# A change to a kernel

A Trainium2 kernel in raw Bass. Each change is traced through the code before it is run; then its result is given, and at the end why.

## The kernel

This version passes the check below. Parts that the changes do not touch are left out, as marked.

~~~python
from contextlib import ExitStack
from concourse import mybir
F32 = mybir.dt.float32
F32R = mybir.dt.float32r
ALU = mybir.AluOpType
ACT = mybir.ActivationFunctionType
AX = mybir.AxisListType
NP = 8
TOK = 512
EPS = 1e-5
TWO_PI = 6.283185307179586
CONST = {}
def const_columns():
    at = 0
# ... lines 15 to 20 left out
class Passed:
    def __init__(self, e):
        self.e = e
        self.at = {}
    def wait_ge(self, sem, count):
        if count > self.at.get(sem.name, 0):
            self.e.wait_ge(sem, count)
            self.at[sem.name] = count
# ... lines 29 to 52 stand in the diff
def f32(ap):
    return ap.bitcast(F32)
def mm(e, o, l, r, start, stop):
    return e.matmul(o, l, r, start=start, stop=stop, skip_group_check=True)
# ... lines 57 to 60 left out
def dma(e, o, i, sem):
    e.dma_start(o, i).then_inc(sem, 16)
class Mem:
    def __init__(self, nc, ctx, a, out):
        self.nc, self.ctx, self.a, self.out = nc, ctx, a, out
        self.PP = [ctx.enter_context(nc.psum_tensor(f"ps{i}", [128, 2, 512], F32)) for i in range(4)]
        self.P = [self.PP[i // 2][:, i % 2, :] for i in range(8)]
        self.C = self.sbt(ctx, "C", [128, NCONST])
        self.X1 = self.sbt(ctx, "X1", [128, 32, 256])
        self.nhalf = self.sbt(ctx, "nhalf", [128, 16])
        self.gcol = self.sbt(ctx, "gcol", [128, 1])
        self.ident = self.const("ident")
        self.scr_me = self.dram("scr_me", [128, 2, 512])
# ... lines 74 to 81 stand in the diff
    def sem(self, name):
        return self.ctx.enter_context(self.nc.semaphore(name))
    def dram(self, name, shape):
        return self.nc.dram_tensor(name, shape, F32).ap()
    def sbt(self, where, name, shape, dt=F32):
        return where.enter_context(self.nc.sbuf_tensor(name, shape, dt))
# ... lines 88 to 143 stand in the diff
    d_wqk = M.sem("a_wqk")
# ... lines 145 to 147 left out
    d_st = [[M.sem(f"a_st{i}_{c}") for c in range(2)] for i in range(3)]
# ... lines 149 to 154 left out
    pe_w1 = M.sem("a_pe_w1")
    pe_w2 = M.sem("a_pe_w2")
    pe_qe = M.sem("a_pe_qe")
# ... lines 158 to 160 left out
    act_th = M.sem("a_act_th")
# ... lines 162 to 166 left out
    dve_xs = M.sem("a_dve_xs")
    dve_qs = M.sem("a_dve_qs")
    dve_w1s = M.sem("a_dve_w1s")
    dve_w2p = M.sem("a_dve_w2p")
# ... lines 171 to 178 left out
    dve_x1 = M.sem("a_dve_x1")
    dve_ag = M.sem("a_dve_ag")
    dve_nrm = M.sem("a_dve_nrm")
# ... lines 182 to 189 left out
    def attend_due(J):
        for u in range(2):
            p = due(J, 14 + 4 * u, 8, NP)
# ... lines 193 to 199 stand in the diff
            w.wait_ge(dve_xs, p)
            dma(e, XT[:, :, :], xT[:, :, p * TOK:(p + 1) * TOK], d_xt)
        def stack(n, c):
            i = n % 3
            w.wait_ge(dve_qs, 4 * n + 2 * c + 2)
            w.wait_ge(pe_w1, 16 * (n - 2))
# ... lines 206 to 226 left out
        for J in PERIODS:
# ... lines 228 to 243 left out
            if p is not None:
                w.wait_ge(dve_x1, 2 * p)
                w.wait_ge(dve_wqk, 2)
                dma(e, XM[:, :, :], x_tm[:, 4 * p:4 * p + 4, :], d_xm)
# ... lines 248 to 254 stand in the diff
            w.wait_ge(dve_wqk, 2)
            w.wait_ge(dve_x, 2 * p + 2)
            w.wait_ge(*free)
            for k in range(2):
                t = mm3(e, P[b][:, :], wqk[:, k1, 0, k, 128 * c:128 * c + 128], wqk[:, k1, 1, k, 128 * c:128 * c + 128],
                        XH[p % 2][:, k, 0, :], XH[p % 2][:, k, 1, :], k == 0, k == 1)
            t.then_inc(pe_proj, 1)
            return dve_qs, 4 * n + 2 * c + 2
        def means(p, free):
            w.wait_ge(d_wts, 144)
            w.wait_ge(dve_xs, p + 1)
            w.wait_ge(*free)
            for c in range(2):
                for k in range(2):
                    t = mm(e, P[6][:, 2 * c:2 * c + 2], wvo[:, 0, k, 128 * c:128 * c + 128], XS[p % 2][:, 2 * k:2 * k + 2],
                           c == 0 and k == 0, k == 1)
            t.then_inc(pe_mv, 1)
            return dve_mm, 2 * p + 1
        def means2(p, free):
            w.wait_ge(dve_mm, 2 * p + 2)
            w.wait_ge(*free)
            for k in range(2):
                for b in range(2):
                    t = mm(e, P[6][32 * b:32 * b + 16, 0:256], MM[:, k, b, :], wvo[:, 1, k, :], k == 0, k == 1)
            t.then_inc(pe_mb, 1)
            return dve_mb, 2 * p + 2
        def w1(s):
# ... lines 282 to 290 left out
        def w2(j, free):
            w.wait_ge(dve_w2p, 1)
            w.wait_ge(act_th, 4 * j + 4)
            w.wait_ge(*free)
            for half in range(2):
                for k in range(4):
                    t = mm(e, P[6][32 * k:32 * k + 32, :], w2p[:, half, :], H1[(4 * j + 2 * half + k // 2) % 8][:, k % 2, :], half == 0, half == 1)
            t.then_inc(pe_w2, 1)
            return dve_ee, j + 1
        def combine_pairs(n, free):
            p = n // 2
            at, _ = CONST["sre"]
            w.wait_ge(dve_ee, 4 * n + 4)
            w.wait_ge(dve_cs, 1)
            w.wait_ge(M.d_const, 32)
            w.wait_ge(*free)
            for g in range(4):
                o = P[7][32 * g:32 * g + 32, :]
                if p < 4:
                    mm(e, o, cs[:, 0, 4 * g + p, :], EE[:, g, :], True, False)
                else:
                    t = mm(e, o, C[:, at:at + 32], EE[:, g, :], True, True)
            if p < 4:
                for half in range(2):
                    for g in range(4):
                        t = mm(e, P[7][32 * g:32 * g + 32, 256 * half:256 * half + 256], cs[:, 1, 4 * g + p, :],
                               EE[:, g, 256 - 256 * half:512 - 256 * half], False, True)
            t.then_inc(pe_qe, 1)
        def norms(n):
            w.wait_ge(act_sq, n + 1)
            for b in range(2):
                t = mm(e, P[7][32 * b:32 * b + 16, 0:256], M.const("hones"), SQ[:, 256 * b:256 * b + 256], True, True)
            t.then_inc(pe_qq, 1)
            return (dve_sm, n // 2 + 1) if n % 2 else (dve_km, n // 2 + 1)
        def attend(p, u, free):
            w.wait_ge(d_ta, 32 * (p + 1))
            w.wait_ge(dve_mb, 2 * p + 2)
            w.wait_ge(d_bo, 32)
            w.wait_ge(*free)
            for v in range(2):
# ... lines 331 to 341 stand in the diff
            mm(e, P[4][:, 32 * h:32 * h + 32], w2T[:, 1, 128 * h:128 * h + 128], hri[:, 1, 0:32], False, True)
        mm(e, P[5][:, 0:1], hri[:, 0, :], b2c[:, 0:1], True, False)
        mm(e, P[5][:, 0:1], hri[:, 1, :], b2c[:, 1:2], False, True).then_inc(pe_fold, 1)
        for J in PERIODS:
            for r in range(2):
                if J < NJ:
                    if J == 0 and r == 0:
                        w.wait_ge(dve_w2p, 1)
# ... lines 350 to 377 stand in the diff
        def step(s):
            half = s % 4 // 2
            w.wait_ge(d_wts, 144)
            w.wait_ge(pe_w1, s + 1)
            w.wait_ge(pe_w2, s // 4 - 1)
            e.activation(H1[s % 8][:, :, :], PP[s % 3][:, :, :], ACT.Tanh, bias=b1c[:, half:half + 1], scale=1.0).then_inc(act_th, 1)
        for J in PERIODS:
# ... lines 385 to 388 left out
            if p is not None:
                w.wait_ge(dve_tx, p + 1)
                w.wait_ge(d_ta, 32 * p)
                e.activation(TX[:, :], RC[:, 0, :], ACT.Exp, bias=0.0, scale=1.0).then_inc(act_tx, 1)
            n = due(J, 5, 4, NIT)
            if n is not None:
# ... lines 395 to 404 stand in the diff
            if k == 0:
                w.wait_ge(d_xt, 16 * (p + 1))
                w.wait_ge(pe_proj, 4 * p - 4)
                e.tensor_copy(XH[p % 2][:, :, 0, :], XT[:, :, :]).then_inc(dve_x, 1)
# ... lines 409 to 415 left out
        def project(n, c, b):
            bias = bqk[:, 1 - n % 2, c:c + 1]
            i = (n - 1) % 3
            w.wait_ge(d_wts, 144)
            w.wait_ge(pe_proj, 2 * n + c + 1)
            w.wait_ge(d_st[i][c], 128 * ((n - 1) // 3 + 1))
            e.tensor_scalar(QS[:, c, 0, :], P[b][:, :], bias, None, ALU.add).then_inc(dve_qs, 1)
            w.wait_ge(dve_qs, 4 * n + 2 * c + 1)
            e.scalar_tensor_tensor(out=QS[:, c, 1, :], in0=P[b][:, :], scalar=bias, in1=f32(QS[:, c, 0, :]),
                                   op0=ALU.add, op1=ALU.subtract).then_inc(dve_qs, 1)
# ... lines 426 to 471 left out
        for J in PERIODS:
# ... lines 473 to 477 left out
            at = attend_due(J)
# ... lines 479 to 501 left out
            if n is not None:
# ... lines 503 to 505 left out
                if n % 2 == 0:
                    w.wait_ge(dve_sm, p)
                    e.tensor_reduce(KM[:, 0:1], o, AX.X, ALU.min)
                    e.tensor_reduce(KM[:, 1:2], o, AX.X, ALU.max).then_inc(dve_km, 1)
                else:
                    w.wait_ge(dve_km, p + 1)
                    w.wait_ge(d_ws, 32 * p)
                    e.tensor_scalar(SM[:, :, 0, :], o.rearrange("q (g t) -> q g t", g=4), KM[:, 0:1], None, ALU.mult)
                    e.tensor_scalar(SM[:, :, 1, :], o.rearrange("q (g t) -> q g t", g=4), KM[:, 1:2], None, ALU.mult).then_inc(dve_sm, 1)
# ... lines 515 to 520 stand in the diff
                w.wait_ge(act_tx, p)
                seq.done(e.reciprocal(RC[:, :, :], WS[:, :, :]))
# ... lines 523 to 525 left out
                e.tensor_tensor(RC[:, 0, :], RC[:, 0, :], RC[:, 1, :], ALU.subtract).then_inc(dve_tx, 1)
# ... lines 527 to 545 left out
            if p is not None:
                w.wait_ge(pool_rs, p + 1)
# ... lines 548 to 554 stand in the diff
        def again(n, c):
            w.wait_ge(dve_qs, 4 * n + 2 * c + 1)
            w.wait_ge(d_st[(n - 1) % 3][c], 128 * ((n - 1) // 3 + 1))
            one.wait()
            one.done(e.tensor_copy(QS[:, c, 2, :], f32(QS[:, c, 0, :])), pool_hi)
        for n in range(2):
            for c in range(2):
                again(n, c)
        for J in PERIODS:
            pr = project_due(J)
            if pr is not None:
                again(*pr)
            p = due(J, 19, 8, NP)
            if p is not None:
                w.wait_ge(dve_ag, p + 1)
                w.wait_ge(dve_nrm, p)
                one.wait()
# ... lines 572 to 621 stand in the diff
    for name, wd in (("me_c1w", 512), ("me_woT", 256), ("ce_wvT", 256), ("ce_wo", 256), ("me_wvT", 256),
                     ("me_eqT", 256), ("ce_synT", 256), ("router_w", 4), ("ce_gen_w", 256), ("ce_f1w", 512)):
        T[name] = FB[:, n:n + 2 * wd].rearrange("p (k n) -> p k n", k=2)
# ... lines 625 to 627 left out
    ME = mid[:, 2048:3072].rearrange("p (k n) -> p k n", k=2)
    RI = mid[:, 3072:3584].rearrange("p (k n) -> p k n", k=2)
    CC = mid[:, 3584:3860]
    CE = mid2[:, 0:520].rearrange("p (k n) -> p k n", k=2)
    vb = mid2[:, 520:528].rearrange("p (v k) -> p v k", v=4)
    vc = mid2[:, 528:1040].rearrange("p (v k n) -> p v k n", v=2, k=2)
    v2 = mid2[:, 1040:1044].rearrange("p (k n) -> p k n", k=2)
    br = mid2[0:2, 1044:1812].rearrange("p (v n) -> p v n", v=3)
    PRODUCTS = ((RI, T["ce_wvT"], T["ce_wo"], 256, 0), (R1, T["me_woT"], T["me_c1w"], 512, 0), (CE, T["ce_synT"], RI, 256, 2),
                (R2, T["me_wvT"], R1, 512, 4), None, (ME, T["me_eqT"], R2, 512, 8))
    d_w = M.sem("b_w")
    d_ones = M.sem("b_ones")
    d_cr = M.sem("b_cr")
    d_ld = [[M.sem(f"b_ld{i}_{h}") for h in range(4)] for i in range(2)]
    d_mr = [M.sem(f"b_mr{i}") for i in range(2)]
    d_T = M.sem("b_T")
    d_V = M.sem("b_V")
    d_fold = M.sem("b_fold")
    pe_g = M.sem("b_pe_g")
    pe_k = M.sem("b_pe_k")
    pe_x = M.sem("b_pe_x")
    pe_v = M.sem("b_pe_v")
    pe_max = M.sem("b_pe_max")
# ... lines 651 to 657 left out
    act_g = M.sem("b_act_g")
# ... lines 659 to 666 left out
    dve_g = M.sem("b_dve_g")
    dve_w = M.sem("b_dve_w")
    dve_ks = M.sem("b_dve_ks")
    dve_red = M.sem("b_dve_red")
# ... lines 671 to 676 left out
    dve_fold = M.sem("b_dve_fold")
    dve_seq = M.dve_seq
    pool_vt = M.sem("b_pool_vt")
# ... lines 680 to 682 left out
    pool_oc = M.sem("b_pool_oc")
# ... lines 684 to 690 stand in the diff
            if B is not None:
                return B, m
        return None
# ... lines 694 to 700 stand in the diff
        return None
# ... lines 702 to 720 left out
    def fold_due(s):
# ... lines 722 to 743 stand in the diff
            w.wait_ge(pe_st, 16 * (B - 2) + 8 + 2 * i + 2)
            k, q = KT[B % 2], QT[B % 2]
# ... lines 746 to 750 left out
        def put_maxima(u):
            q, b = QT[u // 2 % 2], u % 2
            w.wait_ge(act_nr, u + 1)
# ... lines 754 to 761 stand in the diff
            if u is not None:
                put_maxima(u)
            for i in range(4):
# ... lines 765 to 794 stand in the diff
            free[7] = (dve_ks, 2 * B + m + 1)
# ... lines 796 to 801 stand in the diff
            t.then_inc(pe_x, 1)
            free[6] = (act_x, B + 1)
        def prep_v(p, i):
            w.wait_ge(dve_w, 2)
# ... lines 806 to 810 left out
            t.then_inc(pe_v, 1)
            free[6] = (act_vt, 4 * p + i + 1)
        def maxima(s):
            u, i, m = s // 8, s % 8 // 2, s % 2
            B, b = u // 2, u % 2
# ... lines 816 to 821 stand in the diff
                           k[64 * g:64 * g + 48, i, m, 256 * b:256 * b + 256], qc == 0, True)
            t.then_inc(pe_max, 1)
        def rows(u):
            w.wait_ge(dve_ns, 2 * u + 2)
            w.wait_ge(*free[6])
# ... lines 827 to 842 left out
        def values(v):
            u, i = v // 4, v % 4
# ... lines 845 to 851 stand in the diff
# ... lines 852 to 880 left out
        def fold(f):
# ... lines 882 to 899 left out
            else:
                hc = (f - 12) % 4
                vecs = ((0, R2), (1, R1), (2, T["me_c1w"])) if f < 16 else ((3, T["ce_f1w"]),)
                for v, m in vecs:
# ... lines 904 to 915 stand in the diff
# ... lines 916 to 931 left out
            B = x_due(s)
# ... lines 933 to 940 left out
# ... lines 941 to 956 stand in the diff
                w.wait_ge(pe_pv, v + 1)
                w.wait_ge(pe_o, 2 * (v // 4 - 1) + f + 1)
                e.activation(OT[f][:, v % 2, :], P[6][:, 0:256], ACT.Copy).then_inc(act_ot, 1)
# ... lines 960 to 964 left out
            B = x_due(s - 1)
            if B is not None:
                w.wait_ge(pe_x, B + 1)
                w.wait_ge(pool_xs, 3 * B)
                e.activation(XF[:, :], P[6], ACT.Copy).then_inc(act_x, 1)
            v = v_due(s - 1)
# ... lines 971 to 977 stand in the diff
            if u is not None:
# ... lines 979 to 984 stand in the diff
                B, m = k
                w.wait_ge(pe_k, 2 * B + m + 1)
                for i in range(4):
                    w.wait_ge(d_ld[B % 2][i], 64 * ((B - 2) // 2 + 1))
                e.activation(KS[:, B % 2, 0, m, :], P[7], ACT.Copy).then_inc(act_k, 1)
            u = due(s, 14, 8, NU)
            if u is not None:
                w.wait_ge(pool_oc, u + 1)
                w.wait_ge(pool_on, u)
                e.activation(OQ[:, :, :], OC[:, :, :, :].rearrange("p q h e -> p (q h) e"), ACT.Square, bias=0.0, scale=0.25).then_inc(act_oq, 1)
            if 0 <= s < NS:
                w.wait_ge(pe_st, s + 1)
# ... lines 997 to 1015 stand in the diff
# ... lines 1016 to 1019 left out
            if o is not None:
                u, f = o
                w.wait_ge(pe_o, 2 * u + f + 1)
                seq.done(e.reciprocal(ZR[:, :, :, :].rearrange("p q h m -> p q (h m)"), v7[:, :, :, 16]))
                seq.wait()
# ... lines 1025 to 1030 stand in the diff
            if 0 <= t < NS:
# ... lines 1032 to 1043 left out
            if u is not None:
                w.wait_ge(act_oq, u + 1)
                w.wait_ge(pool_on, u)
                e.tensor_reduce(VR[:, :], OQ[:, :, :], AX.X, ALU.add).then_inc(dve_vr, 1)
            k = k_due(s - 1)
            if k is not None:
                B, m = k
# ... lines 1051 to 1056 stand in the diff
                seq.done(e.tensor_scalar(VM[:, :], VM[:, :], 1.0 / 16, None, ALU.mult))
# ... lines 1058 to 1060 left out
                e.tensor_copy(bv[:, :, 0, :], bd[:, 4, :, :]).then_inc(dve_w, 1)
# ... lines 1062 to 1072 stand in the diff
                w.wait_ge(act_oh, u + 1)
                e.tensor_tensor(OH[:, b, c, 1, :, :], low7.rearrange("p (q t) -> p q t", q=2), f32(OH[:, b, c, 0, :, :]), ALU.subtract).then_inc(dve_oh, 1)
# ... lines 1075 to 1087 left out
            if f is not None:
# ... lines 1089 to 1105 left out
                else:
                    at = 0 if f < 16 else 4
# ... lines 1108 to 1117 stand in the diff
            one.wait()
# ... lines 1119 to 1137 stand in the diff
# ... lines 1138 to 1142 left out
            B = x_due(s - 2)
            if B is not None:
                xs = XS[:, B % 2, :, :]
# ... lines 1146 to 1151 stand in the diff
                one.done(e.tensor_tensor(xs[:, 1, :], XF[:, :], f32(xs[:, 0, :]), ALU.subtract), pool_xs)
# ... lines 1153 to 1178 left out
            for v in range(4):
                p = due(s, 68 + 2 * v, 32, NP)
                if p is not None:
# ... lines 1182 to 1187 stand in the diff
WIDTH = {"sw_w1": 1024, "sw_w3": 1024, "ml_w1": 1024, "me": 512, "ce_f1w": 512, "ce": 260}
# ... lines 1189 to 1196 left out
def phase_c(M, before):
    nc, a, P, X1, ident, nhalf = M.nc, M.a, M.P, M.X1, M.ident, M.nhalf
    pc = ExitStack()
    def sbt(name, shape, dt=F32):
        return M.sbt(pc, name, shape, dt)
    with ExitStack() as same:
        WR = {name: M.sbt(same, "R_" + name, [128, 2, n]) for name, n in SIZES}
    W = {name: sbt("W_" + name, [128, 2, n], F32R) for name, n in SIZES}
    cols = sbt("cols", [128, 20])
    BC = sbt("BC", [128, 4, 256])
# ... lines 1207 to 1211 left out
    XH = sbt("XC", [128, 2, 2, TOK], F32R)
# ... lines 1213 to 1224 left out
    BN = sbt("BNc", [128, 4, 6])
    AG = sbt("AGc", [128, 4, 2])
    RS = sbt("RSc", [128, 4])
# ... lines 1228 to 1244 left out
    act_g = M.sem("c_act_g")
    act_ls = M.sem("c_act_ls")
    dve_w = M.sem("c_dve_w")
# ... lines 1248 to 1286 left out
        for sem, count in before:
# ... lines 1288 to 1317 left out
        for sem, count in before:
# ... lines 1319 to 1433 left out
        for sem, count in before:
# ... lines 1435 to 1473 left out
        for sem, count in before:
# ... lines 1475 to 1653 left out
        for sem, count in before:
# ... lines 1655 to 1682 left out
def build_program(nc, a, out):
    with ExitStack() as ctx:
        M = Mem(nc, ctx, a, out)
# ... lines 1686 to 1716 stand in the diff
    g = {k: np.asarray(v) for k, v in inputs.items()}
    A = {k[8:]: v for k, v in g.items() if k.startswith("L0_attn_")}
    X = {k[9:]: v for k, v in g.items() if k.startswith("L0_xattn_")}
# ... lines 1720 to 1724 left out
    def put(name, v):
        at, n = CONST[name]
        c[:, at:at + n] = v
# ... lines 1728 to 1749 left out
    w1 = np.zeros((128, 256), f)
# ... lines 1751 to 1753 left out
    ones = np.zeros((4, 2), f)
# ... lines 1755 to 1760 left out
    hri = np.zeros((8, 2, 128), f)
# ... lines 1762 to 1766 left out
    rot = np.zeros((128, 4, 4), f)
# ... lines 1768 to 1771 left out
    bd = np.zeros((128, 5, 2, 128), f)
# ... lines 1773 to 1809 left out
~~~

## The check

Each version is built for the chip and then run in the instruction-level simulator with its race detector on. The run must end, and the outputs must be finite and agree with the reference within bounds. A version can fail by a data race, a semaphore race, a deadlock, NaN or inf, wrong values, a read of memory that it has not written, or a refusal by the build. The simulator fills memory that was never written with NaN and refuses most reads of bytes that still belong to an earlier tile. The race detector takes semaphore waits and drains, with what follows from them, as order. Queue order serves between TensorE's matmuls and transposes, except in the row-tile case below; on another engine it does not order a compute instruction's write after an earlier compute instruction's read, whatever the distance. It also counts as data races, when nothing orders them, two engines on one PSUM bank and 32-partition quadrant, reads included; two matmuls from different row tiles of one tiling mode into one bank and quadrant; and two Pool instructions in which different Q7 cores both read or both write the same 16 partitions, the cores being counted from each operand's start partition. A wait on an engine's compute instruction covers its earlier compute instructions. Most reads of SBUF or PSUM bytes last written under another tensor's name are refused, padding included.

## Change 1, to the kernel above

~~~diff
--- before.py
+++ after.py
@@ -29,24 +29,37 @@
 class Chain:
     counts = {}
     def __init__(self, w, sem):
-        self.w, self.sem, self.count = w, sem, self.counts.get(sem.name, 0)
+        self.w, self.sem = w, sem
     def done(self, ins):
         ins.then_inc(self.sem, 1)
-        self.count += 1
-        self.counts[self.sem.name] = self.count
+        self.counts[self.sem.name] = self.counts.get(self.sem.name, 0) + 1
     def wait(self):
-        self.w.wait_ge(self.sem, self.count)
+        self.w.wait_ge(self.sem, self.counts.get(self.sem.name, 0))
 class Serial:
     counts = {}
+    last = []
     def __init__(self, w):
-        self.w, self.last = w, None
+        self.w = w
     def wait(self):
         if self.last:
-            self.w.wait_ge(*self.last)
+            self.w.wait_ge(*self.last[0])
     def done(self, ins, sem):
         ins.then_inc(sem, 1)
         self.counts[sem.name] = self.counts.get(sem.name, 0) + 1
-        self.last = sem, self.counts[sem.name]
+        self.last[:] = [(sem, self.counts[sem.name])]
+class Place:
+    def __init__(self, M, at):
+        self.M, self.at = M, at
+    def __call__(self, name, shape, dt=F32):
+        size = 4
+        for n in shape[1:]:
+            size *= n
+        with ExitStack() as here:
+            if self.at:
+                self.M.sbt(here, f"below_{name}", [128, self.at // 4])
+            t = self.M.sbt(here, name, shape, dt)
+        self.at += (size + 31) // 32 * 32
+        return t
 def due(step, first, every, count):
     k, r = divmod(step - first, every)
     return k if r == 0 and 0 <= k < count else None
@@ -74,8 +87,10 @@
         self.scr_ce = self.dram("scr_ce", [128, 2, 260])
         self.scr_col = self.dram("scr_col", [128, 276])
         self.scr_br = self.dram("scr_br", [2, 3, 256])
-        Chain.counts = {}
-        Serial.counts = {}
+        Chain.counts.clear()
+        Serial.counts.clear()
+        Serial.last.clear()
+        self.free = {}
         self.d_const = self.sem("d_const")
         self.dve_seq = self.sem("dve_seq")
         self.pool_seq = self.sem("pool_seq")
@@ -88,56 +103,62 @@
     def const(self, name, rows=128):
         at, n = CONST[name]
         return self.C[0:rows, at:at + n]
+SOON = 57
+SOON_STEPS = {58: -40, 59: -36, 60: -28, 61: -24, 62: -22, 63: -18, 64: -12}
+SOON_STEPS.update({J: -9 + 3 * (J - 65) for J in range(65, 77)})
+FIRST_STEP, LATER_STEP = -52, 25
+def soon(J):
+    if J not in SOON_STEPS:
+        return ()
+    return range(SOON_STEPS.get(J - 1, FIRST_STEP - 1) + 1, SOON_STEPS[J] + 1)
 def phase_a(M):
     nc, a, P, PP, X1, C, ident, nhalf = M.nc, M.a, M.P, M.PP, M.X1, M.C, M.ident, M.nhalf
     NIT = 2 * NP
     NJ = 4 * NIT
-    pa = ExitStack()
-    def sbt(name, shape, dt=F32):
-        return M.sbt(pa, name, shape, dt)
-    raw = sbt("raw_a", [128, 2, 2, 256])
-    wqk = sbt("wqk", [128, 2, 2, 2, 256], F32R)
-    wvo = sbt("wvo", [128, 2, 2, 256])
-    w1r = sbt("w1r", [128, 256])
-    w1h = sbt("w1h", [128, 256], F32R)
-    w1s = sbt("w1s", [128, 256], F32R)
-    b1c = sbt("b1c", [128, 2])
-    bqk = sbt("bqk", [128, 3, 2])
-    w2T = sbt("w2T", [8, 2, 256])
-    hri = sbt("hri", [8, 2, 128])
-    b2c = sbt("b2c", [8, 2])
-    w2p = sbt("w2p", [128, 2, 32])
-    b2p = sbt("b2p", [128, 1])
-    rot = sbt("rot", [128, 16])
-    ang = sbt("ang", [128, 2, 16])
-    neg = sbt("neg", [128, 2, 16])
-    trg = sbt("trg", [128, 2, 16])
-    cs = sbt("cs", [128, 2, 16, 32])
-    angi = sbt("angi", [128, 2, 16], mybir.dt.int32)
-    angf = sbt("angf", [128, 2, 16])
-    lom = sbt("lom", [128, 1])
-    XT = sbt("XT", [128, 2, TOK])
-    XH = [sbt(f"XH{i}", [128, 2, 2, TOK], F32R) for i in range(2)]
+    put = Place(M, 0)
+    XT = put("XT", [128, 2, TOK])
+    XH = [put(f"XH{i}", [128, 2, 2, TOK], F32R) for i in range(2)]
+    wqk = put("wqk", [128, 2, 2, 2, 256], F32R)
+    QS = put("QS", [128, 2, 3, TOK], F32R)
+    ST = {i: put(f"ST{i}", [128, 8, TOK], F32R) for i in (1, 2, 0)}
+    H1 = [put(f"H1_{i}", [128, 2, TOK]) for i in range(8)]
+    EE = put("EE", [128, 4, TOK])
+    cs = put("cs", [128, 2, 16, 32])
+    raw = put("raw_a", [128, 2, 2, 256])
+    wvo = put("wvo", [128, 2, 2, 256])
+    w1r = put("w1r", [128, 256])
+    w1h = put("w1h", [128, 256], F32R)
+    w2T = put("w2T", [8, 2, 256])
+    hri = put("hri", [8, 2, 128])
+    w1s = put("w1s", [128, 256], F32R)
+    SQ = put("SQ", [128, TOK])
+    SM = put("SM", [48, 4, 2, 64])
+    WS = put("WS", [128, 2, 64])
+    RC = put("RC", [128, 2, 64])
+    TX = put("TX", [128, 64])
+    TA = put("TA", [64, 256])
+    MB = put("MB", [64, 256])
+    w2p = put("w2p", [128, 2, 32])
+    MM = put("MM", [128, 2, 2, 16])
+    b1c = put("b1c", [128, 2])
+    bqk = put("bqk", [128, 3, 2])
+    b2c = put("b2c", [8, 2])
+    b2p = put("b2p", [128, 1])
+    rot = put("rot", [128, 16])
+    ang = put("ang", [128, 2, 16])
+    neg = put("neg", [128, 2, 16])
+    trg = put("trg", [128, 2, 16])
+    angi = put("angi", [128, 2, 16], mybir.dt.int32)
+    angf = put("angf", [128, 2, 16])
+    lom = put("lom", [128, 1])
+    KM = put("KM", [48, 2])
+    XS = [put(f"XS{i}", [128, 4]) for i in range(2)]
+    MV = put("MV", [128, 2, 2])
+    BN = put("BN", [128, 4, 6])
+    AG = put("AG", [128, 4, 2])
+    RS = put("RS", [128, 4])
+    M.spare = put.at
     XM = raw[:, :, :, :].rearrange("p a c n -> p (a c) n")
-    QS = sbt("QS", [128, 2, 3, TOK], F32R)
-    ST = [sbt(f"ST{i}", [128, 8, TOK], F32R) for i in range(3)]
-    H1 = [sbt(f"H1_{i}", [128, 2, TOK]) for i in range(8)]
-    EE = sbt("EE", [128, 4, TOK])
-    SQ = sbt("SQ", [128, TOK])
-    KM = sbt("KM", [48, 2])
-    SM = sbt("SM", [48, 4, 2, 64])
-    WS = sbt("WS", [128, 2, 64])
-    RC = sbt("RC", [128, 2, 64])
-    TX = sbt("TX", [128, 64])
-    TA = sbt("TA", [64, 256])
-    MB = sbt("MB", [64, 256])
-    XS = [sbt(f"XS{i}", [128, 4]) for i in range(2)]
-    MV = sbt("MV", [128, 2, 2])
-    MM = sbt("MM", [128, 2, 2, 16])
-    BN = sbt("BN", [128, 4, 6])
-    AG = sbt("AG", [128, 4, 2])
-    RS = sbt("RS", [128, 4])
-    pa.close()
     xT = a["xT"].rearrange("(c p) t -> p c t", c=2)
     x_tm = a["x"].rearrange("(n p) f -> p n f", p=128)
     d_xt = M.sem("a_xt")
@@ -193,7 +214,7 @@
             if p is not None:
                 return p, u
         return None
-    def sync(e):
+    def sync(e, first, step):
         w = Passed(e)
         def load_x(p):
             w.wait_ge(dve_x, 2 * p)
@@ -248,7 +269,11 @@
             pr = project_due(J)
             if pr is not None:
                 stack(*pr)
-    def tensor(e):
+            if J == 50:
+                first()
+            for s in soon(J):
+                step(s)
+    def tensor(e, first, step):
         w = Passed(e)
         def project(n, c, b, free):
             p, k1 = n // 2, 1 - n % 2
@@ -331,11 +356,12 @@
                 t = mm(e, P[6][:, 256 * v:256 * v + 256], TA[32 * u:32 * u + 32, 128 * v:128 * v + 128], MB[32 * u:32 * u + 32, :], v == 0, True)
             t.then_inc(pe_att, 1)
             return dve_x1, 2 * p + u + 1
+        free = M.free
         none = (dve_init, 1)
         free0 = project(0, 0, 6, none)
         free1 = project(0, 1, 7, none)
-        bank6 = project(1, 0, 6, free0)
-        bank7 = project(1, 1, 7, free1)
+        free[6] = project(1, 0, 6, free0)
+        free[7] = project(1, 1, 7, free1)
         w.wait_ge(d_wts, 144)
         for h in range(2):
             mm(e, P[4][:, 32 * h:32 * h + 32], w2T[:, 0, 128 * h:128 * h + 128], hri[:, 0, 0:32], h == 0, False)
@@ -350,28 +376,36 @@
                     w1(4 * J + r)
             at = attend_due(J)
             if at is not None:
-                bank6 = attend(*at, bank6)
+                free[6] = attend(*at, free[6])
             p = due(J, 7, 8, NP)
             if p is not None:
-                bank6 = means(p, bank6)
+                free[6] = means(p, free[6])
             p = due(J, 12, 8, NP)
             if p is not None:
-                bank6 = means2(p, bank6)
+                free[6] = means2(p, free[6])
             n = due(J, 5, 4, NIT)
             if n is not None:
-                combine_pairs(n, bank7)
+                combine_pairs(n, free[7])
             n = due(J, 6, 4, NIT)
             if n is not None:
-                bank7 = norms(n)
+                free[7] = norms(n)
             pr = project_due(J)
             if pr is not None:
-                bank7 = project(*pr, 7, bank7)
+                free[7] = project(*pr, 7, free[7])
+            if J == SOON:
+                first()
+            if J < NJ:
+                for s in soon(J):
+                    step(s)
             for r in range(2, 4):
                 if J < NJ:
                     w1(4 * J + r)
             if 1 <= J <= NJ:
-                bank6 = w2(J - 1, bank6)
-    def scalar(e):
+                free[6] = w2(J - 1, free[6])
+            if J >= NJ:
+                for s in soon(J):
+                    step(s)
+    def scalar(e, first, step_b):
         w = Passed(e)
         w.wait_ge(dve_ang, 1)
         e.activation(trg[:, :, :], ang[:, :, :], ACT.Sin, bias=0.0, scale=1.0).then_inc(act_trig, 1)
@@ -395,10 +429,14 @@
                 w.wait_ge(pe_qe, n + 1)
                 w.wait_ge(pe_qq, n)
                 e.activation(SQ[:, :], P[7][:, :], ACT.Square, bias=0.0, scale=1.0).then_inc(act_sq, 1)
+            if J == SOON:
+                first()
+            for s in soon(J):
+                step_b(s)
             for r in range(2, 4):
                 if J < NJ:
                     step(4 * J + r)
-    def vector(e):
+    def vector(e, first, step):
         w = Passed(e)
         seq = Chain(w, dve_seq)
         def split_x(p, k):
@@ -515,6 +553,10 @@
             pr = project_due(J)
             if pr is not None:
                 project(*pr, 7)
+            if J == SOON:
+                first()
+            for s in soon(J):
+                step(s)
             p = due(J, 11, 8, NP)
             if p is not None:
                 w.wait_ge(d_ws, 32 * (p + 1))
@@ -548,7 +590,7 @@
                 for v in range(4):
                     t = e.tensor_scalar(X1[:, 4 * p + v, :], X1[:, 4 * p + v, :], AG[:, v, 0:1], RS[:, v:v + 1], ALU.subtract, ALU.mult)
                 t.then_inc(dve_nrm, 1)
-    def gpsimd(e):
+    def gpsimd(e, first, step):
         w = Passed(e)
         one = Serial(w)
         one.done(e.memset(nhalf[:, :], -0.5), pool_seq)
@@ -572,50 +614,59 @@
                 one.done(e.tensor_scalar(RS[:, :], AG[:, :, 1], EPS, None, ALU.add), pool_seq)
                 one.wait()
                 one.done(e.tensor_tensor(RS[:, :], RS[:, :], nhalf[:, 0:4], ALU.pow), pool_rs)
-    return sync, tensor, scalar, vector, gpsimd, (dve_nrm, NP)
+            if J == SOON:
+                first()
+            for s in soon(J):
+                step(s)
+    ends = {"xs": (dve_xs, NP), "stack": [(d_st[0][c], 128 * 6) for c in range(2)], "nrm": dve_nrm, "w1": pe_w1, "w2": (pe_w2, NJ),
+            "tanh": act_th, "combine": (pe_qe, NIT), "start": (dve_w2p, 1)}
+    return sync, tensor, scalar, vector, gpsimd, ends
 LEAD = 14
 NU = 4 * NP
 NB = 2 * NP
 NS = 8 * NU
-def phase_b(M, before):
+LAST_STEP = NS + 51
+def phase_b(M, a_end):
     nc, a, P, PP, X1, ident, nhalf = M.nc, M.a, M.P, M.PP, M.X1, M.ident, M.nhalf
-    pb = ExitStack()
-    def sbt(name, shape, dt=F32):
-        return M.sbt(pb, name, shape, dt)
-    with ExitStack() as same:
-        FB = M.sbt(same, "FB", [128, 11312])
-    KS = sbt("KS", [128, 2, 3, 2, TOK], F32R)
-    XS = sbt("XSb", [128, 2, 3, TOK], F32R)
-    CH = [sbt(f"CH{i}", [128, 2, 2, TOK], F32R) for i in range(2)]
-    CR = sbt("CR", [128, 2, TOK])
-    XF = sbt("XF", [128, TOK])
-    G = sbt("G", [128, 2, 2, 2, 128], F32R)
-    bv = sbt("bdv", [128, 2, 2, 128], F32R)
-    wo = sbt("wob", [128, 2, 2, 256], F32R)
-    ngain = sbt("ngain", [128, 1])
-    VT = [sbt(f"VT{i}", [128, 4, 16, 32]) for i in range(2)]
-    KT = [sbt(f"KT{i}", [128, 4, 2, TOK], F32R) for i in range(2)]
-    QT = [sbt(f"QT{i}", [128, 4, 2, 256], F32R) for i in range(2)]
-    with ExitStack() as same:
-        bd = M.sbt(same, "bd", [128, 5, 2, 128])
-        wor = M.sbt(same, "wor", [128, 2, 256])
-    PX = [sbt(f"PX{i}", [128, 2, 2, 256]) for i in range(3)]
-    NM = [sbt(f"NM{i}", [128, 2, 2, 2, 4]) for i in range(2)]
-    NS2 = [sbt(f"NS2_{i}", [128, 8, 2, 4], F32R) for i in range(2)]
-    NR = [sbt(f"NR{i}", [32, 256], F32R) for i in range(2)]
-    OT = [sbt(f"OT{i}", [128, 2, 256]) for i in range(2)]
-    ZR = sbt("ZR", [128, 2, 4, 2])
-    PR = sbt("PR", [128, 2, 16, 16])
-    OC = sbt("OC", [128, 2, 8, 16])
-    OQ = sbt("OQ", [128, 16, 16])
-    VM = sbt("VM", [128, 16])
-    VR = sbt("VR", [128, 16])
-    ON = sbt("ON", [128, 2, 128])
-    OH = sbt("OH", [128, 2, 2, 2, 2, 128], F32R)
-    BN = sbt("BNb", [128, 4, 6])
-    AG = sbt("AGb", [128, 4, 2])
-    RS = sbt("RSb", [128, 4])
-    pb.close()
+    put = Place(M, 0)
+    KS = put("KS", [128, 2, 3, 2, TOK], F32R)
+    CH0 = put("CH0", [128, 2, 2, TOK], F32R)
+    G = put("G", [128, 2, 2, 2, 128], F32R)
+    bv = put("bdv", [128, 2, 2, 128], F32R)
+    XF = put("XF", [128, TOK])
+    XS = put("XSb", [128, 2, 3, TOK], F32R)
+    wo = put("wob", [128, 2, 2, 256], F32R)
+    KT0 = put("KT0", [128, 4, 2, TOK], F32R)
+    PX = [put(f"PX{i}", [128, 2, 2, 256]) for i in range(3)]
+    OT = [put(f"OT{i}", [128, 2, 256]) for i in range(2)]
+    KT = [KT0, put("KT1", [128, 4, 2, TOK], F32R)]
+    VT0 = put("VT0", [128, 4, 16, 32])
+    QT1 = put("QT1", [128, 4, 2, 256], F32R)
+    CH = [CH0, put("CH1", [128, 2, 2, TOK], F32R)]
+    PR = put("PR", [128, 2, 16, 16])
+    OC = put("OC", [128, 2, 8, 16])
+    OQ = put("OQ", [128, 16, 16])
+    VT = [VT0, put("VT1", [128, 4, 16, 32])]
+    ones = put("ones_b", [4, 2, TOK], F32R)
+    ON = put("ON", [128, 2, 128])
+    OH = put("OH", [128, 2, 2, 2, 2, 128], F32R)
+    put = Place(M, M.spare)
+    CR = put("CR", [128, 2, TOK])
+    bd = put("bd", [128, 5, 2, 128])
+    wor = put("wor", [128, 2, 256])
+    NM = [put(f"NM{i}", [128, 2, 2, 2, 4]) for i in range(2)]
+    NS2 = [put(f"NS2_{i}", [128, 8, 2, 4], F32R) for i in range(2)]
+    NR = [put(f"NR{i}", [32, 256], F32R) for i in range(2)]
+    ngain = put("ngain", [128, 1])
+    kones = put("kones_b", [4, 2])
+    ZR = put("ZR", [128, 2, 4, 2])
+    VM = put("VM", [128, 16])
+    VR = put("VR", [128, 16])
+    BN = put("BNb", [128, 4, 6])
+    AG = put("AGb", [128, 4, 2])
+    RS = put("RSb", [128, 4])
+    QT = [Place(M, M.spare + 4096)("QT0", [128, 4, 2, 256], F32R), QT1]
+    FB = Place(M, 0)("FB", [128, 11312])
     ctxT = a["ctxT"].rearrange("(c p) t -> p c t", c=2)
     T = {}
     n = 0
@@ -684,7 +735,17 @@
     pool_on = M.sem("b_pool_on")
     pool_nrm = M.sem("b_pool_nrm")
     pool_seq = M.pool_seq
-    STEPS = range(-52, NS + 52)
+    def after(w, *names):
+        for name in names:
+            if name == "stack":
+                for end in a_end[name]:
+                    w.wait_ge(*end)
+            elif name == "all":
+                w.wait_ge(a_end["nrm"], NP)
+            else:
+                w.wait_ge(*a_end[name])
+    def after_stack(w, n):
+        w.wait_ge(a_end["w1"], 16 * (n + 1))
     def k_due(s):
         for m in range(2):
             B = due(s, 8 * m - 37, 16, NB)
@@ -694,7 +755,7 @@
     def x_due(s):
         return due(s, -41, 16, NB)
     def v_due(s):
-        for i, at in enumerate((-17, -7, -3, -1)):
+        for i, at in enumerate((-7, -3, -1, 1)):
             p = due(s, at, 32, NP)
             if p is not None:
                 return p, i
@@ -722,22 +783,26 @@
         return due(s, NS - 12, 1, 20)
     def sync(e):
         w = Passed(e)
-        w.wait_ge(*before)
         def load_ctx(p):
             w.wait_ge(pool_c, 4 * p)
             dma(e, CR[:, :, :], ctxT[:, :, p * TOK:(p + 1) * TOK], d_cr)
-        load_ctx(0)
-        dma(e, bd[:, :, :, :], a["bdw"], d_w)
-        dma(e, wor[:, :, :], a["xwoT"].rearrange("(c p) n -> p c n", c=2), d_w)
-        dma(e, AG[0:4, 0, :], a["kones"], d_ones)
-        def ones_rows():
+        def ones_rows(i):
             w.wait_ge(dve_w, 5)
-            for i in range(2):
-                for g in range(2):
-                    dma(e, f32(KT[i][64 * g + 48:64 * g + 52, :, :, :]).rearrange("r i m t -> r i (m t)"),
-                        f32(OH[0:4, 0, :, :, :, :]).rearrange("r c l q t -> r (c l q t)").unsqueeze(1).to_broadcast([4, 4, 1024]), d_ones)
+            if i:
+                after(w, "w2")
+            else:
+                after_stack(w, 14)
+            for g in range(2):
+                dma(e, f32(KT[i][64 * g + 48:64 * g + 52, :, :, :]).rearrange("r i m t -> r i (m t)"),
+                    f32(ones[:, :, :]).rearrange("r m t -> r (m t)").unsqueeze(1).to_broadcast([4, 4, 1024]), d_ones)
         def load(B, i):
             p, c = B // 2, B % 2
+            if B == 0:
+                after_stack(w, 14)
+                w.wait_ge(dve_w, 4)
+                w.wait_ge(pe_g, 1)
+            if B == 1:
+                after(w, "w2")
             w.wait_ge(pool_ks, 2 * B + 2)
             w.wait_ge(dve_ks, 2 * B + 2)
             w.wait_ge(pool_xs, 3 * B + 3)
@@ -754,8 +819,24 @@
             w.wait_ge(pe_st, 8 * (u - 4) + 8)
             for g in range(2):
                 dma(e, f32(q[64 * g + 48:64 * g + 52, :, b, :]), f32(NR[u % 2][16 * g:16 * g + 16, :]), d_mr[u % 2])
-        for s in STEPS:
-            p = due(s, -40, 32, NP - 1)
+        def load_fold():
+            for i in range(4):
+                w.wait_ge(d_ld[0][i], 64 * NP)
+                w.wait_ge(d_ld[1][i], 64 * NP)
+            w.wait_ge(pe_v, 4 * NP)
+            for name in T:
+                dma(e, T[name], a[name].rearrange("(c p) n -> p c n", c=2), d_T)
+            for o, name in ((vb, "vb"), (vc, "vc"), (v2, "v2"), (br, "br")):
+                dma(e, o, a[name], d_V)
+            dma(e, CC[:, 0:20], a["cols"], d_V)
+            dma(e, CC[:, 20:276], a["BC"][:, 0, :], d_V)
+        def first():
+            load_ctx(0)
+            dma(e, bd[:, :, :, :], a["bdw"], d_w)
+            dma(e, wor[:, :, :], a["xwoT"].rearrange("(c p) n -> p c n", c=2), d_w)
+            dma(e, kones[:, :], a["kones"], d_ones)
+        def step(s):
+            p = due(s, -36, 32, NP - 1)
             if p is not None:
                 load_ctx(p + 1)
             u = due(s, -4, 8, NU)
@@ -765,30 +846,25 @@
                 B = due(s, 2 * i - 23, 16, NB)
                 if B is not None:
                     load(B, i)
-            if s == -16:
-                ones_rows()
+            for i, at in enumerate((-16, -6)):
+                if s == at:
+                    ones_rows(i)
             if s == NS - 28:
-                for i in range(4):
-                    w.wait_ge(d_ld[1][i], 64 * NP)
-                w.wait_ge(pe_v, 4 * NP)
-                for name in T:
-                    dma(e, T[name], a[name].rearrange("(c p) n -> p c n", c=2), d_T)
-                for o, name in ((vb, "vb"), (vc, "vc"), (v2, "v2"), (br, "br")):
-                    dma(e, o, a[name], d_V)
-                dma(e, CC[:, 0:20], a["cols"], d_V)
-                dma(e, CC[:, 20:276], a["BC"][:, 0, :], d_V)
-        w.wait_ge(dve_fold, 20)
-        dma(e, M.scr_ce, CE, d_fold)
-        dma(e, M.scr_col, CC, d_fold)
-        dma(e, M.scr_br, br, d_fold)
-        dma(e, M.scr_me, ME, d_fold)
+                load_fold()
+            if s == LAST_STEP:
+                w.wait_ge(dve_fold, 20)
+                dma(e, M.scr_ce, CE, d_fold)
+                dma(e, M.scr_col, CC, d_fold)
+                dma(e, M.scr_br, br, d_fold)
+                dma(e, M.scr_me, ME, d_fold)
+        return first, step
     def tensor(e):
         w = Passed(e)
-        free = {6: (dve_g, 1), 7: (dve_g, 1)}
+        free = M.free
         low = P[6][:, 0:256]
-        w.wait_ge(*before)
         def prep_k(B, m):
             p, c = B // 2, B % 2
+            w.wait_ge(dve_g, 1)
             w.wait_ge(pool_c, 4 * p + 2 * c + 2)
             w.wait_ge(*free[7])
             mm3(e, P[7], G[:, m, c, 0, :], G[:, m, c, 1, :], CH[p % 2][:, c, 0, :], CH[p % 2][:, c, 1, :], True, True).then_inc(pe_k, 1)
@@ -796,6 +872,7 @@
         def prep_x(B):
             p, c = B // 2, B % 2
             w.wait_ge(M.d_const, 32)
+            w.wait_ge(a_end["nrm"], p + 1)
             w.wait_ge(*free[6])
             for i in range(4):
                 t = e.transpose(P[6][:, 128 * i:128 * i + 128], X1[:, 4 * p + i, 128 * c:128 * c + 128], ident)
@@ -816,6 +893,7 @@
             k, q = KT[B % 2], QT[B % 2]
             w.wait_ge(d_ld[B % 2][i], 64 * (B // 2 + 1))
             w.wait_ge(dve_red, s - 1)
+            w.wait_ge(a_end["tanh"], 16 * 2 * NP)
             for qc in range(2):
                 for g in range(2):
                     t = mm(e, P[2 * (s % 2) + g][:, 256 * qc:256 * qc + 256], q[64 * g:64 * g + 48, i, b, 128 * qc:128 * qc + 128],
@@ -845,7 +923,7 @@
             p, c, b = u // 4, u // 2 % 2, u % 2
             w.wait_ge(act_ex, 8 * u + 2 * i + 2)
             w.wait_ge(act_vt, 4 * p + 2 * b + 2)
-            w.wait_ge(pool_vt, 4)
+            w.wait_ge(pool_vt, 2 + 2 * min(p, 1))
             w.wait_ge(*free[6])
             for kc in range(2):
                 for g in range(2):
@@ -904,12 +982,15 @@
                     for k in range(2):
                         t = mm(e, P[b][:, 0:1], m[:, k, 128 * hc:128 * hc + 128], vb[:, v, k:k + 1], v in (0, 3) and k == 0, v in (2, 3) and k == 1)
             t.then_inc(pe_fold, 1)
-        w.wait_ge(d_w, 32)
-        for m in range(2):
-            for c in range(2):
-                t = mm(e, P[6][:, 128 * (2 * m + c):128 * (2 * m + c) + 128], bd[:, 2 * m + 1, c, :], bd[:, 2 * m, c, :], m == 0 and c == 0, True)
-        t.then_inc(pe_g, 1)
-        for s in STEPS:
+        def first():
+            w.wait_ge(d_w, 32)
+            w.wait_ge(*free[6])
+            for m in range(2):
+                for c in range(2):
+                    t = mm(e, P[6][:, 128 * (2 * m + c):128 * (2 * m + c) + 128], bd[:, 2 * m + 1, c, :], bd[:, 2 * m, c, :], m == 0 and c == 0, True)
+            t.then_inc(pe_g, 1)
+            free[6] = (dve_g, 1)
+        def step(s):
             if 0 <= s + LEAD < NS:
                 maxima(s + LEAD)
             if 0 <= s < NS:
@@ -941,16 +1022,18 @@
             f = fold_due(s)
             if f is not None:
                 fold(f)
+        return first, step
     def scalar(e):
         w = Passed(e)
-        w.wait_ge(*before)
-        w.wait_ge(pe_g, 1)
         v6 = P[6].rearrange("p (m c n) -> p m c n", m=2, c=2)
         low, low7 = P[6][:, 0:256], P[7][:, 0:256]
-        for c in range(2):
-            t = e.activation(G[:, :, c, 0, :], v6[:, :, c, :], ACT.Copy)
-        t.then_inc(act_g, 1)
-        for s in STEPS:
+        def first():
+            after(w, "xs", "stack")
+            w.wait_ge(pe_g, 1)
+            for c in range(2):
+                t = e.activation(G[:, :, c, 0, :], v6[:, :, c, :], ACT.Copy)
+            t.then_inc(act_g, 1)
+        def step(s):
             v = values_due(s - 1)
             if v is not None:
                 f = v % 4 // 2
@@ -971,7 +1054,7 @@
             if v is not None:
                 p, i = v
                 w.wait_ge(pe_v, 4 * p + i + 1)
-                w.wait_ge(pool_vt, 4)
+                w.wait_ge(pool_vt, 2 + 2 * min(p, 1))
                 w.wait_ge(pe_pv, 16 * (p - 1))
                 e.activation(VT[p % 2][:, i, :, 0:16], low.rearrange("p (h e) -> p h e", h=16), ACT.Copy).then_inc(act_vt, 1)
             u = turn_n_due(s - 1)
@@ -979,6 +1062,7 @@
                 p, c, b = u // 4, u // 2 % 2, u % 2
                 w.wait_ge(pe_n, u + 1)
                 w.wait_ge(pe_out, 4 * (p - 1) + 2 * b + 2)
+                after(w, "all")
                 e.activation(OH[:, b, c, 0, :, :], low7.rearrange("p (q t) -> p q t", q=2), ACT.Copy).then_inc(act_oh, 1)
             k = k_due(s - 1)
             if k is not None:
@@ -997,19 +1081,22 @@
                 w.wait_ge(pe_pv, (s - 3) // 2 + 1)
                 w.wait_ge(dve_w, 4)
                 e.activation(PX[s % 3][:, :, :, :], PP[2][:, :, :].rearrange("p g (c q) -> p g c q", c=2), ACT.Exp, bias=0.0, scale=0.25).then_inc(act_ex, 1)
+        return first, step
     def vector(e):
         w = Passed(e)
         seq = Chain(w, dve_seq)
-        w.wait_ge(*before)
-        e.tensor_scalar(ngain[:, :], M.gcol[:, :], -1.0, None, ALU.mult)
-        w.wait_ge(act_g, 1)
         v6 = P[6].rearrange("p (m c n) -> p m c n", m=2, c=2)
         v7 = P[7].rearrange("p (q n e) -> p q n e", q=2, e=32)
         low, low7 = P[6][:, 0:256], P[7][:, 0:256]
-        for c in range(2):
-            t = e.tensor_tensor(G[:, :, c, 1, :], v6[:, :, c, :], f32(G[:, :, c, 0, :]), ALU.subtract)
-        t.then_inc(dve_g, 1)
-        for s in STEPS:
+        def first():
+            after(w, "stack")
+            w.wait_ge(act_g, 1)
+            for c in range(2):
+                t = e.tensor_tensor(G[:, :, c, 1, :], v6[:, :, c, :], f32(G[:, :, c, 0, :]), ALU.subtract)
+            t.then_inc(dve_g, 1)
+            w.wait_ge(M.d_const, 32)
+            e.tensor_scalar(ngain[:, :], M.gcol[:, :], -1.0, None, ALU.mult)
+        def step(s):
             o = out_due(s - 1)
             if o is not None:
                 p, b, qc = o
@@ -1025,6 +1112,7 @@
                 seq.done(e.tensor_scalar(ZR[:, :, :, 1], ZR[:, :, :, 1], ngain[:, 0:1], None, ALU.mult))
                 seq.wait()
                 w.wait_ge(pool_oc, u)
+                after(w, "combine")
                 e.tensor_tensor(PR[:, :, 8 * f:8 * f + 8, :], v7[:, :, :, 0:16],
                                 ZR[:, :, :, :].rearrange("p q h m -> p q (h m)").unsqueeze(3).to_broadcast([128, 2, 8, 16]), ALU.mult).then_inc(dve_pr, 1)
             t = s + LEAD
@@ -1051,6 +1139,7 @@
                 w.wait_ge(act_k, 2 * B + m + 1)
                 e.tensor_tensor(KS[:, B % 2, 2, m, :], P[7], f32(KS[:, B % 2, 0, m, :]), ALU.subtract).then_inc(dve_ks, 1)
             if s == -35:
+                w.wait_ge(d_w, 32)
                 w4 = bd[:, 4, :, :].rearrange("p c (h e) -> p (c h) e", e=16)
                 seq.done(e.tensor_reduce(VM[:, :], w4, AX.X, ALU.add))
                 seq.wait()
@@ -1062,11 +1151,12 @@
                 w.wait_ge(dve_w, 1)
                 e.tensor_tensor(bv[:, :, 1, :], bd[:, 4, :, :], f32(bv[:, :, 0, :]), ALU.subtract).then_inc(dve_w, 1)
             if s == -30:
+                after_stack(w, 13)
                 e.tensor_copy(wo[:, :, 0, :], wor[:, :, :]).then_inc(dve_w, 1)
                 w.wait_ge(dve_w, 3)
                 e.tensor_tensor(wo[:, :, 1, :], wor[:, :, :], f32(wo[:, :, 0, :]), ALU.subtract).then_inc(dve_w, 1)
                 w.wait_ge(d_ones, 16)
-                e.tensor_copy(OH[0:4, 0, :, :, :, :].rearrange("r c l q t -> r c (l q t)"), AG[0:4, 0, :].unsqueeze(2).to_broadcast([4, 2, TOK])).then_inc(dve_w, 1)
+                e.tensor_copy(ones[:, :, :], kones[:, :].unsqueeze(2).to_broadcast([4, 2, TOK])).then_inc(dve_w, 1)
             u = turn_n_due(s - 1)
             if u is not None:
                 c, b = u // 2 % 2, u % 2
@@ -1108,10 +1198,10 @@
                     col = CC[:, at + (f - 12) % 4:at + (f - 12) % 4 + 1]
                     t = e.tensor_tensor(col, col, o[:, 0:1], ALU.add)
                 t.then_inc(dve_fold, 1)
+        return first, step
     def gpsimd(e):
         w = Passed(e)
         one = Serial(w)
-        w.wait_ge(*before)
         def split_ctx(p, k):
             c = k // 2
             hi = CH[p % 2][:, c, 0, :]
@@ -1119,19 +1209,29 @@
             if k % 2 == 0:
                 w.wait_ge(d_cr, 16 * (p + 1))
                 w.wait_ge(pe_v, 4 * (p - 1))
+                if p == 1:
+                    after(w, "combine")
                 one.done(e.tensor_copy(hi, CR[:, c, :]), pool_c)
             else:
                 one.done(e.tensor_tensor(CH[p % 2][:, c, 1, :], CR[:, c, :], f32(hi), ALU.subtract), pool_c)
-        for k in range(4):
-            split_ctx(0, k)
-        for i in range(2):
+        def clear_vt(i):
             one.wait()
             one.done(e.memset(VT[i][:, :, :, :], 0.0), pool_vt)
             one.wait()
             one.done(e.memset(VT[i][:, :, :, 16:17], 1.0), pool_vt)
-        for s in STEPS:
+        def first():
+            after(w, "xs", "stack")
             for k in range(4):
-                p = due(s, 2 * k - 24, 32, NP - 1)
+                split_ctx(0, k)
+        def step(s):
+            if s == -10:
+                after(w, "w2")
+                clear_vt(0)
+            if s == 23:
+                after(w, "all")
+                clear_vt(1)
+            for k in range(4):
+                p = due(s, 2 * k - 14, 32, NP - 1)
                 if p is not None:
                     split_ctx(p + 1, k)
             k = k_due(s - 2)
@@ -1146,6 +1246,7 @@
                 w.wait_ge(act_x, B + 1)
                 for i in range(4):
                     w.wait_ge(d_ld[B % 2][i], 64 * ((B - 2) // 2 + 1))
+                after_stack(w, 13)
                 one.wait()
                 one.done(e.tensor_copy(xs[:, 0, :], XF[:, :]), pool_xs)
                 one.wait()
@@ -1182,6 +1283,7 @@
                     one.wait()
                     one.done(e.tensor_scalar(X1[:, 4 * p + v, :], X1[:, 4 * p + v, :], AG[:, v, 0:1], RS[:, v:v + 1], ALU.subtract, ALU.mult),
                              pool_nrm if v == 3 else pool_seq)
+        return first, step
     return sync, tensor, scalar, vector, gpsimd, ((pool_nrm, NP), (d_fold, 64))
 SIZES = (("sw_w1", 2048), ("sw_w3", 2048), ("sw_w2", 2048), ("ml_w1", 2048), ("ml_w2", 2048),
          ("me", 1024), ("me_c2w", 1024), ("ce_f1w", 1024), ("ce_f2w", 1024), ("ce_gen_w", 512), ("ce", 520))
@@ -1686,31 +1788,42 @@
         sync_a, tensor_a, scalar_a, vector_a, gpsimd_a, end_a = phase_a(M)
         sync_b, tensor_b, scalar_b, vector_b, gpsimd_b, end_b = phase_b(M, end_a)
         sync_c, tensor_c, scalar_c, vector_c, gpsimd_c = phase_c(M, end_b)
+        later = range(LATER_STEP, LAST_STEP + 1)
         with nc.Block() as block:
             @block.sync
             def _(e):
-                sync_a(e)
-                sync_b(e)
+                first, step = sync_b(e)
+                sync_a(e, first, step)
+                for s in later:
+                    step(s)
                 sync_c(e)
             @block.scalar
             def _(e):
-                scalar_a(e)
-                scalar_b(e)
+                first, step = scalar_b(e)
+                scalar_a(e, first, step)
+                for s in later:
+                    step(s)
                 scalar_c(e)
             @block.vector
             def _(e):
-                vector_a(e)
-                vector_b(e)
+                first, step = vector_b(e)
+                vector_a(e, first, step)
+                for s in later:
+                    step(s)
                 vector_c(e)
             @block.gpsimd
             def _(e):
-                gpsimd_a(e)
-                gpsimd_b(e)
+                first, step = gpsimd_b(e)
+                gpsimd_a(e, first, step)
+                for s in later:
+                    step(s)
                 gpsimd_c(e)
             @block.tensor
             def _(e):
-                tensor_a(e)
-                tensor_b(e)
+                first, step = tensor_b(e)
+                tensor_a(e, first, step)
+                for s in later:
+                    step(s)
                 tensor_c(e)
 def layout(inputs):
     import numpy as np
~~~

### Trace

Step 1. The diff, hunk by hunk.
- `Chain` and `Serial`: counts and `last` become shared by every instance; `Mem` clears them.
- `Place`: lays tensors at chosen byte offsets; every offset is freed again, so overlap depends only on the numbers.
- `SOON_STEPS`, `soon`, `later`: phase b's steps -52..24 run inside phase a's periods 58..76, and 25 onwards after it.
- Phase a: a new buffer order; `M.spare` is the end; `bank6`/`bank7` become `M.free`; `ends` replaces one end mark.
- Phase b: a new layout over phase a, plus `CR`, `bd`, `wor`, `NM`, `NS2`, `NR` and small ones from `M.spare`; `QT0` at `M.spare + 4096`; `FB` at 0.
- Phase b bodies: `before` gives way to `after`, `after_stack` and single waits; `ones` and `kones` are new; `VT` is cleared later; `prep_v` and `split_ctx` steps move.
- `build_program`: `first, step` are passed into phase a.

Step 2. Shared chains. `Serial.last[:] = [(sem, count)]` is a class list, so phase b's `one.wait()` waits on the latest Pool instruction traced in either phase. Within one engine, trace order is issue order, so the count always belongs to an earlier instruction. `Chain.wait` reads the running count of `dve_seq` in the same way, and only vector increments it in the printed lines. No self-wait arises.

Step 3. Step coverage. `soon(58)` is range(-52, -39), `soon(59)` is -39..-36, and `soon(76)` ends at -9+33 = 24; `later` starts at 25. Nothing is skipped or doubled, provided `PERIODS` reaches 76, which is on a line left out.

Step 4. Phase a offsets in bytes per partition. `XT` 0, `XH` 4096..20480, `wqk` to 28672, `QS` to 40960, `ST1` to 57344, `ST2` to 73728, `ST0` to 90112, `H1` to 122880, `EE` to 131072, `cs` to 135168, `raw` and `wvo` to 143360. The small ones end at `M.spare` = 158592.

Step 5. Phase b's lower region. `KS` 0..24576 lies on `XT`, `XH` and part of `wqk`. `CH0`, `G`, `bv` and `XF` end at 40960. `XSb` and `wo` fill `ST1`; `KT0` is `ST2`; `PX` and `OT` are `ST0`; `KT1`, `VT0` and `QT1` are `H1`; `CH1` is `EE`. Does each first writer wait for the old readers?
- `wo` waits `after_stack(w, 13)`, pe_w1 at 224; 13 % 3 = 1, the last user of `ST1`.
- `KT0` waits `after_stack(w, 14)`; 14 % 3 = 2, the last user of `ST2`.
- `KT1` and `QT1` wait `after(w, "w2")`, the last reading of `H1`.
- `CH1` waits `after(w, "combine")` at p == 1, the last reading of `EE`.
These lines close the lower region.

Step 6. The upper region. From `put = Place(M, M.spare)`, offsets counted from spare:
- `CR` [128,2,512]: 0..4096.
- `bd` [128,5,2,128]: 1280 words, 5120 bytes, 4096..9216.
- `wor` [128,2,256]: 2048 bytes, 9216..11264.
- `NM0`, `NM1` [128,2,2,2,4]: 128 bytes each, 11264..11520.
- `NS2_0`, `NS2_1`: 256 bytes each, 11520..12032.
- `NR0` [32,256]: 12032..13056.
`QT = [Place(M, M.spare + 4096)("QT0", [128, 4, 2, 256], F32R), QT1]` takes 4*2*256*4 = 8192 bytes, 4096..12288. `bd` and `wor` together give only 7168. Is the rest free? It is not: the last 1024 bytes, exactly `QT0[:, 3, 1, :]`, cover both `NM`, both `NS2` and the first 256 bytes of `NR0`.

Step 7. Are those buffers alive together? `load(B, i)` for B = 0 and i = 3 falls at s = 2*3-23 = -17 and fills the q rows of slice 3. Its wait `w.wait_ge(dve_w, 4)` protects `bd` and `wor`; nothing in it speaks of `NM`. `maxima(s)` reads `q[64 * g:64 * g + 48, i, b, 128 * qc:...]`, so slice (3, 1) is read at maxima steps 14 and 15. Between them, vector reduces maxima from t = 0 on (t = s + LEAD, so s = -14). The exact `NM` line is left out, but `NM` and `NS2` are the maxima buffers, and `dve_red` counts each such step. So `NM0` is written over loaded queries before they are read.

Step 8. Is that write ordered after the DMA of slice 3? At t = 0, the maxima matmul waits `d_ld[B % 2][i]` with i = 0 only. `d_ld[0][3]` is a separate semaphore, first waited on by TensorE at t = 6. The Trainium skill's DMA page says DMAs through the same engine or queue are not ordered and only the full completion count shows landed data, so `d_ld[0][0]` proves nothing about i = 3. Could another path bring `d_ld[0][3]` to vector? Scalar's `KS` copy for B = 2 waits it at 64, but `k_due` gives s = -5, run at -4. Pool's `xs` copy for B = 2 waits it around s = -7. Both come after vector's s = -14. The printed lines therefore give no order between the DMA write of `QT0` slice 3 and the first `NM0` writes: two writes to the same bytes.

Step 9. What follows if the run goes on: at maxima step 14 TensorE reads bytes of `QT0` last written under `NM0`, which the simulator refuses. That is later in the program than the unordered write. `put_maxima(1)` also writes rows 48..63 of slice (3, 1) over `NM` and `NS2`.

Step 10. Other places, briefly. `FB` reaches 45248, over `KS`, `CH0`, `G`, `bv`, `XF` and part of `XSb`; `load_fold` waits all `d_ld` at 64 * NP and `pe_v`. `VT1` over `raw` and `wvo` waits `after(w, "all")`. `clear_vt(0)` at s = -10 gives pool_vt 2 before the values wait of 2 + 0. `free[6]` and `free[7]` carry the bank hand-over from phase a, since both phases use the same `M.free`. `OH` over `SQ` and `SM` waits "all" in its scalar writer. None of these gives an earlier fault.

Step 11. Weighing. The 1024-byte overlap is plain arithmetic from printed shapes. Met first is the unordered pair of the `load(0, 3)` write and the `NM0` writes from s = -14, a data race; the refused read of `QT0` at maxima step 14 ranks second, and would lead if the detector does not flag the write pair. The forecast is a data race.

Verdict before the run: it fails with a data race (chance of passing: 4 in 100).

### Result

The version failed with a data race.

~~~text
RaceCondition: Single-core race (core 0)
WRITE(NM0) without proper synchronization with prior op WRITE(QT0) that updates b_ld0_3 to 32, but this WRITE only waited on b_ld0_3 >= 0. The prior op is SDMA packets on HWDGE queue of SP (qSPDynamicHW) engines 0,1,2,3,4,5,6,7,8,9,10,11,12,13,14,15 (#332 on engine 0).
Prior Instruction I-516 :  SP DMACopy out=[dt.float32@QT0_set+1536:[[2048, 48], [1, 1], [1, 512]]] in=[dt.float32@XSb_set+294912:[[3072, 16], [512, 3], [1, 512]]] queue=qSPDynamicHW mode=Copy oob_is_err=True cce_op=AluOpType.bypass single_packet=False ant_dge_precooked=False  update:S[b_ld0_3]+=16
Current Instruction I-4445 : DVE TensorReduce wait:S[b_pe_max]>=1 out=[dt.float32@NM0_set:[[32, 128], [8, 2], [16, 2]]] in=[dt.float32@ps0_set:[[1024, 128], [256, 4], [1, 256]]] op=AluOpType.max axis=AxisListType.X negate=True  update:S[b_dve_red]++1
~~~

## Trying a fix

Steps 6 to 8 found this: the unordered pair is `WRITE(QT0)`, load(0, 3) updating `b_ld0_3`, and `WRITE(NM0)` by the DVE reduce I-4445, which waited only on `b_pe_max`. The two live tensors need disjoint bytes, so the buffers after `wor` must start at `M.spare + 12288`.

~~~diff
--- before.py
+++ after.py
@@ -655,4 +655,5 @@
     bd = put("bd", [128, 5, 2, 128])
     wor = put("wor", [128, 2, 256])
+    put.at = M.spare + 4096 + 8192
     NM = [put(f"NM{i}", [128, 2, 2, 2, 4]) for i in range(2)]
     NS2 = [put(f"NS2_{i}", [128, 8, 2, 4], F32R) for i in range(2)]
~~~

`QT0` now overlies only `bd` and `wor`, whose reads load(0, i) awaits through `pe_g` and `dve_w`. All later small buffers move up 1024 bytes and end at 174112 above the fixed tensors; with the 32768 bytes of `X1` that likely fits, though the width of `C` is unprinted. The main risk is a deadlock hidden so far: the scalar wait on "all" before `OH`, whose step rests on the left-out `turn_n_due`. Chance of passing: 80 in 100.

The patched version deadlocked.

~~~text
DeadlockException: Deadlock detected!
simulate(): machine quiescent with 23 timeline(s) still parked — deadlock:
  core 0 I-12018: parked on DeviceAcquire { device: Engine { engine: PE, component: WAIT_STAGE }, role: OTHER, parts: DeviceParts { mask: 65535, mode: 0 } }
  core 0 I-12018: parked on SemWait { wait: SyncWait { sync_type: semaphore, id: 182, ant_name: Some("b_act_ex"), wait_mode: sem_ge_imm, wait_value: Some(25), wait_reg: None }, receive_overhead_ns: 29 }
  core 0 I-12019: parked on DeviceAcquire { device: Engine { engine: PE, component: WAIT_STAGE }, role: OTHER, parts: DeviceParts { mask: 65535, mode: 0 } }
  core 0 I-12020: parked on DeviceAcquire { device: Engine { engine: PE, component: WAIT_STAGE }, role: OTHER, parts: DeviceParts { mask: 65535, mode: 0 } }
[cut]
~~~

### A second try, on top of the first

The data race on `NM0` and `QT0` is gone; a deadlock it hid now shows. In the cut message PE waits for `b_act_ex` 25, likely the left-out wait of softmax step 25, so scalar never issued the exp of step 24. Both `after(w, "all")` waits, scalar's before `OH` and Pool's at s = 23, need `dve_nrm` at 8. Vector traces steps 22 to 24 in period 76 before its last normalisation, likely in that period too. If step 24 needs `act_oh` or Pool's later output, a cycle closes; the change's `"nrm"` wait in `after` sets it off. A repair needs an earlier mark that still covers `OH` and `VT1`: `dve_x1` at `2 * NP`, after the last `attend` read `TA`, `MB` and the last use of `XM`; `AG`, `RS` lie outside both.

~~~diff
--- before.py
+++ after.py
@@ -619,5 +619,5 @@
             for s in soon(J):
                 step(s)
-    ends = {"xs": (dve_xs, NP), "stack": [(d_st[0][c], 128 * 6) for c in range(2)], "nrm": dve_nrm, "w1": pe_w1, "w2": (pe_w2, NJ),
+    ends = {"xs": (dve_xs, NP), "stack": [(d_st[0][c], 128 * 6) for c in range(2)], "nrm": dve_nrm, "x1": (dve_x1, 2 * NP), "w1": pe_w1, "w2": (pe_w2, NJ),
             "tanh": act_th, "combine": (pe_qe, NIT), "start": (dve_w2p, 1)}
     return sync, tensor, scalar, vector, gpsimd, ends
@@ -743,5 +743,5 @@
                     w.wait_ge(*end)
             elif name == "all":
-                w.wait_ge(a_end["nrm"], NP)
+                w.wait_ge(*a_end["x1"])
             else:
                 w.wait_ge(*a_end[name])
~~~

The last `attend` falls in period 74, so vector can likely reach `dve_x1` 16 before steps 22 to 24, and neither scalar nor Pool then waits on the final normalisation. `prep_x` keeps its own `nrm` wait for `X1`. The risks are a left-out later reader of the bytes under `OH` or `VT1`, which would become a race, and a different cycle behind the cut message. Chance of passing: 60 in 100.

The patched version passed the check.

The run confirms the two patches together; the patched version was not run on a chip. Both cure faults: the first spends 1024 more bytes per partition, and the second waits for an earlier mark, so the interleaving stays. Which of the two "all" waits closed the cycle is unproven, since one line moved both and the try guessed at left-out lines. "so scalar never issued the exp" says more than the message, which shows only that the count of `b_act_ex` had not reached 25. The name "all" now says too much.

## Why change 1 failed

The race follows the message and the Trainium skill's DMA page: a DMA's data has landed only at its full semaphore count. Before the change the allocator gave live buffers bytes of their own.

The deadlock follows from in-order engines: an engine may not await a mark that another engine reaches only behind work that itself awaits what the first engine does after that wait. Before the change every engine issued all of phase a ahead of phase b (`vector_a(e)` before `vector_b(e)`), so phase a's last normalisation depended on no phase b step. The runs bear out that `dve_nrm` at its last count was too late and `dve_x1` at `2 * NP` is early enough; the left-out steps of the cycle are not shown.

A chip would be harmed by the overlap: the bytes are shared, so a landed query row is replaced by maxima, or the other way round, before maxima steps 14 and 15 read it (not run).

The trace in hindsight. Steps 6 to 8 decided the race.

Step 9 is false in "writes rows 48..63": `put_maxima` writes `q[64 * g + 48:64 * g + 52, ...]`, rows 48..51 and 112..115.

Step 5 overreaches in "These lines close the lower region": the quoted lines serve `wo`, `KT0`, `KT1`, `QT1` and `CH1`; `KS`, `CH0`, `G`, `bv`, `XF`, `XSb`, `PX`, `OT` and `VT0` lie there too and get no line.

Step 10 looked at both "all" waits only for the bytes they protect, and did not ask whether vector could reach `dve_nrm` 8 while its steps up to 24 stand first. The deadlock of the first try lay there.

Step 7 rested on a left-out line for `NM`; the message settles that vector writes `NM0` from `b_pe_max>=1`. Step 3 rested on the unseen `PERIODS`.

The refused read of `QT0` that step 9 expected never showed; in the patched version `NM` starts past `QT0`.

To carry over. When a buffer is placed by a hand-picked offset over others taken to be dead, add up its bytes against theirs: any excess lands on whatever the running allocator placed next. If both buffers are live at once, they need bytes of their own. If one is dead before the other is written, look for an order, direct or through other engines, from its last use (for a DMA, its full semaphore count) to the other's first write. When two phases are interleaved, also ask of each wait for an end mark whether the engine that gives it can get there without anything that the waiter does after the wait.
